# A change to a kernel

A Trainium2 kernel in raw Bass. Each change is traced through the code before it is run; then its result is given, and at the end why.

## The inputs

The reference program's inputs, by name, type and shape:

~~~text
x: float32 [128, 128, 128]
adj: float32 [128, 128]
L0_gnn_Wg0: float32 [128, 128]
L0_gnn_bg0: float32 [128]
L0_gnn_Wg1: float32 [128, 128]
L0_gnn_bg1: float32 [128]
L0_gnn_Wih: float32 [4, 512, 128]
L0_gnn_Whh: float32 [4, 512, 128]
L0_gnn_bih: float32 [4, 512]
L0_gnn_bhh: float32 [4, 512]
L1_gnn_W: float32 [128, 384]
L2_gnn_W1: float32 [256, 128]
L2_gnn_b1: float32 [256]
L2_gnn_g1: float32 [256]
L2_gnn_be1: float32 [256]
L2_gnn_W2: float32 [128, 256]
L2_gnn_b2: float32 [128]
L2_gnn_g2: float32 [128]
L2_gnn_be2: float32 [128]
L3_gnn_W: float32 [3, 128, 128]
L3_gnn_bias: float32 [128]
~~~

## The kernel

This version passes the check below. Parts that the changes do not touch are left out, as marked.

~~~python
from contextlib import ExitStack
import concourse.bass as bass
from concourse import mybir
ALU = mybir.AluOpType
ACT = mybir.ActivationFunctionType
AX = mybir.AxisListType
F32 = mybir.dt.float32
F32R = mybir.dt.float32r
BF16 = mybir.dt.bfloat16
P = 128
EPS = 1e-5
MASKED = -1e30
LANES = 3
LB = 8
LC = LB * P
HALF = LC // 2
GB = 4
GC = GB * P
HEADS = 4
DH = P // HEADS
VW = 2 * DH
SKIPS = 4
I, F, G, O = range(4)
SP_ORDER = """
load_0 load_1 load_2
"""
PE_ORDER = """
# ... lines 28 to 32 left out
ACT_ORDER = """
# ... lines 34 to 41 left out
DVE_ORDER = """
# ... lines 43 to 51 left out
POOL_ORDER = """
# ... lines 53 to 56 left out
def order_of(text):
    return [(w[:w.index("_")].rstrip("0123456789"),
             int(w[:w.index("_")].lstrip("abcdefghijklmnopqrstuvwxyz") or 0),
             int(w[w.index("_") + 1]), w.count("'")) for w in text.split()]
def lstm_steps():
    steps = [(1, 0, 0, P, (I, G, O)), (1, 0, 1, P, (I, G, O))]
    for p in range(2, SKIPS + 1):
        for t in range(p):
            steps.append((p, t, None, P // p, (I, G, O) if t == 0 else (I, G, F, O)))
    return steps
def wait_if(eng, sem, value):
    if not (isinstance(value, int) and value <= 0):
        eng.wait_ge(sem, value)
def gnn_stack(nc, x_sbd, adj, adjT, Wg0, bg0, Wg1, bg1, WihT, WhhT, bih, bhh, Wqkv, W1T, b1, g1, be1,
              W2T, b2, g2, be2, W3, bias3, out_tbd):
    B = x_sbd.shape[1]
    UNITS = B // LB
    GROUPS = B // GB
    STEPS = lstm_steps()
    NSTEP = len(STEPS)
    NGATE = sum(len(s[4]) for s in STEPS)
    NLATER = sum(s[1] > 0 for s in STEPS)
# ... lines 79 to 81 left out
    BEHIND = 2
    PEEL = BEHIND + 1
    FULL = UNITS // LANES
    def exists(lane, rr):
        return rr >= 0 and rr * LANES + lane < UNITS
    def units_of(lane):
        return (UNITS - lane + LANES - 1) // LANES
    def cycles(eng, order, do):
        for k in range(PEEL):
            for at, (_, _, lane, late) in enumerate(order):
                if exists(lane, k - late):
                    do(at, k - late, k)
        with eng.Fori(PEEL, FULL) as k:
            for at, (_, _, lane, late) in enumerate(order):
                do(at, k - late if late else k, k)
        for k in range(FULL, FULL + PEEL + 1):
            for at, (_, _, lane, late) in enumerate(order):
                if exists(lane, k - late):
                    do(at, k - late, k)
# ... lines 101 to 114 left out
    with ctx:
        def sb(name, cols, dt=F32):
            return ctx.enter_context(nc.sbuf_tensor(name, [P, cols], dt))
        def sem(name):
            return ctx.enter_context(nc.semaphore(name))
        def lane_sems(name):
            return [sem(f"{name}_{s}") for s in range(LANES)]
        banks = ctx.enter_context(nc.psum_tensor("banks", [P, 8, 512], F32))
# ... lines 123 to 127 left out
            def __init__(self, whole, at=0):
                self.whole, self.at = whole, at
            def take(self, cols):
                self.at += cols
                assert self.at <= self.whole.shape[1], (self.at, self.whole.shape)
                return self.whole[:, self.at - cols:self.at]
        def pair(pool, cols):
            return (pool.take(cols), pool.take(cols))
        def cut(hl, a, b):
            return (hl[0][:, a:b], hl[1][:, a:b])
        c = Area(consts)
        ident = c.take(P)
        gcn_bias0 = c.take(P)
        gcn_bias1 = c.take(P)
        out_bias = c.take(1)
        lstm_bias = c.take(SKIPS * 4)
        bias_parts = c.take(2 * SKIPS * 4)
        minus_half = c.take(2 * LB)
        bn_cols = c.take(16)
        bn_work = c.take(32)
        small = [c.take(6 * LB + 6 * LB) for _ in range(LANES)]
        rden = c.take(GB * HEADS)
        maxes = c.take(GB * HEADS)
# ... lines 151 to 155 left out
        r = Area(early.enter_context(nc.sbuf_tensor("early_rounded", [P, LANES * 4 * LC + 2 * (7 * 4 + 3) * P],
# ... lines 157 to 159 left out
        mid_r = [mid_h[lane][0] for lane in range(LANES)]
        h_r = [mid_h[lane][1] for lane in range(LANES)]
        x_r = h_r
        wih_r = pair(r, SKIPS * 4 * P)
        whh_r = pair(r, (SKIPS - 1) * 4 * P)
        wg0_r, wg1_r, adjT_r = pair(r, P), pair(r, P), pair(r, P)
        hs_r = mid_r
        f = Area(early.enter_context(nc.sbuf_tensor("early_scratch", [P, LANES * 9 * HALF], F32)))
        x_in = [f.take(LC) for _ in range(LANES)]
        h_f = [f.take(LC) for _ in range(LANES)]
        gate_all = [f.take(4 * HALF) for _ in range(LANES)]
        gate_f = [[g[:, j * HALF:(j + 1) * HALF] for j in range(4)] for g in gate_all]
        tmp = [g[:, 0:LC] for g in gate_all]
        cell_f = [f.take(HALF) for _ in range(LANES)]
        hs_f = [g[O] for g in gate_f]
        w = Area(xs_all)
# ... lines 176 to 194 left out
        rm = Area(mid.enter_context(nc.sbuf_tensor("attention_rounded", [P, 20 * GC], F32R)))
        xT_r, q_r = pair(rm, GC), pair(rm, GC)
        kd_r = [pair(rm, HEADS * GC) for _ in range(2)]
        fm = Area(mid.enter_context(nc.sbuf_tensor("attention_scratch", [P, 18 * GC], F32)))
# ... lines 199 to 217 left out
        x2_away = nc.dram_tensor("x2_away", [P, B, P], F32, kind="Internal").ap()
# ... lines 219 to 226 left out
        x_loaded = lane_sems("x_loaded")
        x_hi, x_lo = lane_sems("x_hi"), lane_sems("x_lo")
        gcn_sums = lane_sems("gcn_sums")
        gcn_biased = lane_sems("gcn_biased")
        gcn_hi, gcn_lo = lane_sems("gcn_hi"), lane_sems("gcn_lo")
        gate_sums = lane_sems("gate_sums")
        gates_open = lane_sems("gates_open")
        cell_parts = lane_sems("cell_parts")
        cells = lane_sems("cells")
        cell_tanh = lane_sems("cell_tanh")
        states = lane_sems("states")
        states_hi, states_lo = lane_sems("states_hi"), lane_sems("states_lo")
        h_turned = lane_sems("h_turned")
        norm_work = lane_sems("norm_work")
        variances, rstds = lane_sems("variances"), lane_sems("rstds")
        x1_kept = lane_sems("x1_kept")
        def mm3(pe, out, wt, mv, start=True, stop=True):
            pe.matmul(out, wt[0], mv[0], start=start, stop=False)
            pe.matmul(out, wt[1], mv[0], start=False, stop=False)
            return pe.matmul(out, wt[0], mv[1], start=False, stop=stop)
        def f32(ap):
            return ap.bitcast(F32)
        def by_batch(ap, n):
            return ap.rearrange("q (b t) -> q b t", b=n)
        def windows(ap, step):
            p, t, half, nw, _ = step
            if half is not None:
                return ap[:, half * HALF:(half + 1) * HALF]
            return by_batch(ap, LB)[:, :, 0:nw * p].rearrange("q b (w p) -> q b w p", p=p)[:, :, :, t]
        def step_cols(step):
            return HALF if step[2] is not None else LB * step[3]
        def like_windows(ap, step):
            n = step_cols(step)
            return ap[:, 0:n] if step[2] is not None else ap[:, 0:n].rearrange("q (b w) -> q b w", b=LB)
        SETS = {step[0:3]: at % 2 for at, step in enumerate(order_of(PE_ORDER))}
        assert len(SETS) % 2 == 0
        def bank_set(what, n, lane):
            return SETS[(what, n, lane)]
        def bank(which, n):
            return banks[:, 4 * which + n, :]
        def ln_cols(s, nb):
            t = small[s]
            st = t[:, 0:6 * nb].rearrange("q (b k) -> q b k", k=6)
            rest = [t[:, 6 * LB + j * LB:6 * LB + j * LB + nb] for j in range(6)]
            return st, rest
        def ln_statistics(dve, y, s, nb, work, base, done, negate=False):
            st, (d, m2, q, mean, var, _) = ln_cols(s, nb)
            for b in range(nb):
                ins = nc.vector.bn_stats(st[:, b, :], y[:, b * P:(b + 1) * P])
            ins.then_inc(work, 1)
            dve.wait_ge(work, base + 1)
            nc.vector.tensor_tensor(d, st[:, :, 1], st[:, :, 4], ALU.subtract)
            nc.vector.scalar_tensor_tensor(out=m2, in0=st[:, :, 2], scalar=P * EPS, in1=st[:, :, 5],
                                           op0=ALU.add, op1=ALU.add).then_inc(work, 1)
            dve.wait_ge(work, base + 2)
            nc.vector.scalar_tensor_tensor(out=q, in0=d, scalar=0.25, in1=d, op0=ALU.mult, op1=ALU.mult)
            nc.vector.scalar_tensor_tensor(out=mean, in0=d, scalar=-0.5 if negate else 0.5, in1=st[:, :, 4],
                                           op0=ALU.mult, op1=ALU.subtract if negate else ALU.add).then_inc(work, 1)
            dve.wait_ge(work, base + 3)
            nc.vector.scalar_tensor_tensor(out=var, in0=m2, scalar=1.0 / P, in1=q,
                                           op0=ALU.mult, op1=ALU.add).then_inc(done, 1)
        def ln_moments(pool, s, nb, work, base, done):
            st, (d, m2, q, mean, var, half) = ln_cols(s, nb)
            pool.wait_ge(work, base + 1)
            nc.gpsimd.tensor_tensor(d, st[:, :, 1], st[:, :, 4], ALU.subtract)
            nc.gpsimd.tensor_tensor(m2, st[:, :, 2], st[:, :, 5], ALU.add).then_inc(work, 1)
            pool.wait_ge(work, base + 2)
# ... lines 294 to 296 left out
            nc.gpsimd.tensor_tensor(q, half, half, ALU.mult)
            nc.gpsimd.tensor_tensor(mean, st[:, :, 4], half, ALU.subtract).then_inc(work, 1)
            pool.wait_ge(work, base + 4)
            nc.gpsimd.tensor_tensor(var, m2, q, ALU.add).then_inc(done, 1)
        def ln_sums(y, s, nb):
            st, _ = ln_cols(s, nb)
            for b in range(nb):
                ins = nc.vector.bn_stats(st[:, b, :], y[:, b * P:(b + 1) * P])
            return ins
        def ln_rstd(s, nb):
            _, (_, _, _, _, var, rstd) = ln_cols(s, nb)
            return nc.gpsimd.tensor_tensor(rstd, var, minus_half[:, 0:nb], ALU.pow)
        def ln_apply(dst, y, s, nb):
            _, (_, _, _, mean, _, rstd) = ln_cols(s, nb)
            for b in range(nb):
                ins = nc.vector.tensor_scalar(dst[:, b * P:(b + 1) * P], y[:, b * P:(b + 1) * P],
                                              mean[:, b:b + 1], rstd[:, b:b + 1], ALU.subtract, ALU.mult)
            return ins
        xg_copied, x_turned, xT_hi, xT_lo = sem("xg_copied"), sem("x_turned"), sem("xT_hi"), sem("xT_lo")
# ... lines 316 to 324 left out
        ATT_WORK = 6
        LN_WORK = 4
# ... lines 327 to 345 left out
        NCONV, NLSTM = 5, 6
        def key_block(ap, h):
            return ap.rearrange("q (b h j) -> q b h j", b=GB, h=HEADS)[h * DH:(h + 1) * DH, :, h, :]
        def xcols(g, n=GC):
            if isinstance(g, int):
                return xs_all[:, g * n:(g + 1) * n]
            return xs_all[:, bass.ds(g * n, n)]
        def round_batches(rr, lane):
            first = rr * (LANES * LB) + lane * LB
            return slice(first, first + LB) if isinstance(first, int) else bass.ds(first, LB)
        block = ctx.enter_context(nc.Block())
        @block.sync
        def _(sp):
            def load(dst, src, sem=weights_in):
                sp.dma_start(dst, src).then_inc(sem, 16)
# ... lines 361 to 365 left out
            ORDER = order_of(SP_ORDER)
            def do(at_event, rr, k):
                what, n, lane, _ = ORDER[at_event]
                if what == "load":
                    wait_if(sp, norm_work[lane], rr * 5 - 3)
                    sp.dma_start(by_batch(x_in[lane], LB), x_sbd[:, round_batches(rr, lane), :])\
                      .then_inc(x_loaded[lane], 16)
            cycles(sp, ORDER, do)
# ... lines 374 to 382 left out
            def rows(g):
                return slice(g * GB, g * GB + GB) if isinstance(g, int) else bass.ds(g * GB, GB)
            def put_away(g):
                sp.wait_ge(x2_kept, g + 1)
                sp.dma_start(x2_away[:, rows(g), :], by_batch(x2_f, GB)).then_inc(x2_stored, 16)
            put_away(0)
            with sp.Fori(1, GROUPS) as g:
                put_away(g)
            def fetch(g, u):
                if isinstance(g, int) and g == 0:
                    sp.wait_ge(x2_stored, 16 * GROUPS)
                    sp.wait_ge(bn1_done, 2 * GROUPS)
                wait_if(sp, ln3_work, (g - 2) * LN_WORK + 1)
                sp.dma_start(by_batch(x2_back[u], GB), x2_away[:, rows(g), :]).then_inc(x2_loaded[u], 16)
            def put(g, u):
                sp.wait_ge(out_ready, g + 1)
                sp.dma_start(out_tbd[:, rows(g), :], by_batch(o_f[u], GB)).then_inc(out_stored[u], 16)
            for g in range(3):
                fetch(g, g % 2)
# ... lines 402 to 410 left out
        LATE = 5 + 1 + 6
        @block.gpsimd
        def _(pool):
            nc.gpsimd.memset(ident, 0.0).then_inc(ident_zero, 1)
            nc.gpsimd.memset(minus_half, -0.5).then_inc(pow_ready, 1)
            nc.gpsimd.memset(ones_sq, 1.0).then_inc(ones_made, 1)
# ... lines 417 to 419 left out
            for n, (name, (hi, lo)) in enumerate(splits[:3]):
                pool.wait_ge(weights_hi, n + 1)
                nc.gpsimd.tensor_tensor(lo, raw[name], f32(hi), ALU.subtract).then_inc(weights_lo, 1)
            pool.wait_ge(pow_ready, 1)
            ORDER = order_of(POOL_ORDER)
            def do(at_event, rr, k):
# ... lines 426 to 430 left out
                if what == "low":
                    p, t = STEPS[n][0:2]
                    src, dst = (h_f[lane], h_r[lane]) if t == p - 1 else (hs_f[lane], hs_r[lane])
                    view = windows if t == p - 1 else like_windows
                    pool.wait_ge(states_hi[lane], rr * (NSTEP - 1) + n + 1)
                    nc.gpsimd.tensor_tensor(view(dst[1], STEPS[n]), view(src, STEPS[n]), f32(view(dst[0], STEPS[n])),
                                            ALU.subtract).then_inc(states_lo[lane], 1)
                if what == "statistics":
                    pool.wait_ge(variances[lane], rr + 1)
                    ln_rstd(lane, LB).then_inc(rstds[lane], 1)
            cycles(pool, ORDER, do)
            pool.wait_ge(late_weights_in, 16 * LATE)
# ... lines 443 to 447 left out
            def do(what, part, g, place):
# ... lines 449 to 462 left out
                if what == "x2_low":
                    pool.wait_ge(x2_hi, g + 1)
                    nc.gpsimd.tensor_tensor(x2_r[1], x2_f, f32(x2_r[0]), ALU.subtract).then_inc(x2_lo, 1)
            def prepare():
                for part in kd_r[1]:
                    nc.gpsimd.memset(f32(part), 0.0).then_inc(k_zeros, 1)
                for v in vals:
                    nc.gpsimd.memset(v, 1.0).then_inc(v_ones, 1)
                pool.wait_ge(hat_work_done, 4)
                nc.gpsimd.tensor_tensor(hat_work[:, 5:6], hat_work[:, 4:5], minus_half[:, 0:1], ALU.pow)\
                  .then_inc(hat_pow, 1)
            def split_late_weights():
                for n, (name, (hi, lo)) in enumerate(splits2):
                    pool.wait_ge(late_hi, n + 1)
                    nc.gpsimd.tensor_tensor(lo, raw2[name], f32(hi), ALU.subtract).then_inc(late_lo, 1)
            groups(pool, [("add", 0, 3), ("rstd", 0, 3), ("copy", 0, 0), ("x2_low", 0, 3)], do, pairs=3)
            pool.wait_ge(bn_var, 1)
            nc.gpsimd.tensor_tensor(bn_work[:, 8:10], bn_work[:, 6:8], minus_half[:, 0:2], ALU.pow)\
              .then_inc(bn_rstd, 1)
            def second_pass(i, u):
                g = i * 2 + u
                pool.wait_ge(aggb_hi, g + 1)
                nc.gpsimd.tensor_tensor(agg_r[u][1], xcols(g), f32(agg_r[u][0]), ALU.subtract).then_inc(aggb_lo, 1)
            def hidden_low(i, u):
                g = i * 2 + u
                pool.wait_ge(hid_hi, g * 2 + 2)
                nc.gpsimd.tensor_tensor(hid_r[u][1][:, GC:2 * GC], hid_f[1], f32(hid_r[u][0][:, GC:2 * GC]),
                                        ALU.subtract).then_inc(hid_lo, 1)
            second_pass(0, 0)
            with pool.Fori(0, GROUPS // 2 - 1) as i:
# ... lines 493 to 502 left out
            def do(what, part, g, place):
# ... lines 504 to 506 left out
                if what == "third_low":
                    pool.wait_ge(x3_hi, g + 1)
                    nc.gpsimd.tensor_tensor(x3_r[place][1], x3_f[place], f32(x3_r[place][0]), ALU.subtract)\
                      .then_inc(x3_lo, 1)
                if what == "fourth":
# ... lines 512 to 519 left out
        def _(act):
            def copy(dst, src):
                return nc.scalar.activation(dst, src, ACT.Copy)
# ... lines 523 to 528 left out
            act.wait_ge(rowsum_product, 1)
            copy(gcn_bias0, bank(0, 0)[:, 0:P]).then_inc(bias0_made, 1)
            act.wait_ge(lstm_weights_in, 16 * NLSTM)
            for name, (hi, _) in splits[3:]:
                copy(hi, raw[name]).then_inc(weights_hi, 1)
            act.wait_ge(consts_made, 1)
            ORDER = order_of(ACT_ORDER)
            def do(at_event, rr, k):
                what, n, lane, _ = ORDER[at_event]
                if what == "split":
                    act.wait_ge(x_loaded[lane], rr * 16 + 16)
                    copy(x_r[lane][0], x_in[lane]).then_inc(x_hi[lane], 1)
                if what == "gcn":
                    for half in range(2):
                        cols = slice(half * HALF, (half + 1) * HALF)
                        at = 2 * n + half
                        if n == 0:
                            act.wait_ge(gcn_sums[lane], rr * 8 + at + 1)
                            copy(mid_r[lane][0][:, cols], bank(bank_set(what, n, lane), half)).then_inc(gcn_hi[lane], 1)
                        elif n == 1:
                            act.wait_ge(gcn_biased[lane], rr * 4 + half + 1)
                            nc.scalar.activation(h_r[lane][0][:, cols], tmp[lane][:, cols], ACT.Relu)\
                              .then_inc(gcn_hi[lane], 1)
                        elif n == 2:
                            act.wait_ge(gcn_biased[lane], rr * 4 + 2 + half + 1)
                            copy(mid_r[lane][0][:, cols], tmp[lane][:, cols]).then_inc(gcn_hi[lane], 1)
                        else:
                            act.wait_ge(gcn_sums[lane], rr * 8 + at + 1)
                            nc.scalar.activation(h_r[lane][0][:, cols], bank(bank_set(what, n, lane), 2 + half), ACT.Relu)\
                              .then_inc(gcn_hi[lane], 1)
                if what == "gates":
                    step = STEPS[n]
                    cols = step_cols(step)
                    if n:
                        act.wait_ge(states[lane], rr * NSTEP + n)
                    for j, gate in enumerate(step[4]):
                        act.wait_ge(gate_sums[lane], rr * NGATE + gate_at[n] + j + 1)
                        at = (step[0] - 1) * 4 + gate
                        nc.scalar.activation(gate_f[lane][gate][:, 0:cols],
                                             bank(bank_set("lstm", n, lane), gate)[:, 0:cols],
                                             ACT.Tanh if gate == G else ACT.Sigmoid,
                                             bias=lstm_bias[:, at:at + 1]).then_inc(gates_open[lane], 1)
                if what == "tanh":
                    cols = step_cols(STEPS[n])
                    act.wait_ge(cells[lane], rr * NSTEP + n + 1)
                    nc.scalar.activation(gate_f[lane][G][:, 0:cols], cell_f[lane][:, 0:cols], ACT.Tanh)\
                      .then_inc(cell_tanh[lane], 1)
            cycles(act, ORDER, do)
            def do(what, part, g, place):
                if what == "turned":
                    act.wait_ge(x_turned, g + 1)
                    wait_if(act, v_sums, g)
                    copy(xT_r[0], banks[:, 4, :]).then_inc(xT_hi, 1)
# ... lines 582 to 586 left out
                if what == "keys":
                    act.wait_ge(k_sums, g + 1)
                    if isinstance(g, int) and g < 2:
                        act.wait_ge(k_zeros if g else k0_zeros, 2)
                    wait_if(act, scores, (g - 1) * GB)
                    for h in range(HEADS):
                        copy(key_block(kd_r[place][0], h), by_batch(banks[h * DH:(h + 1) * DH, 4, :], GB))\
                            .then_inc(k_hi, 1)
                if what == "queries":
# ... lines 596 to 620 left out
            def hidden(i, u):
                g = i * 2 + u
                for m in range(2):
                    act.wait_ge(w1b_sums, g * 2 + m + 1)
                    wait_if(act, hid_lo, g * 2)
                    nc.scalar.activation(hid_f[m], banks[:, 2 * u + m, :], ACT.Relu, bias=bn_work[:, 14 + m:15 + m],
                                         scale=bn_work[:, 10 + m:11 + m]).then_inc(hid_kept, 1)
            def second_sums(i, u):
                g = i * 2 + u
                act.wait_ge(w2_sums, g + 1)
                copy(xcols(g), banks[:, 4 + u, :]).then_inc(z_kept, 1)
            def hidden_pair(i):
                hidden(i, 1)
                second_sums(i, 0)
                hidden(i + 1, 0)
                second_sums(i, 1)
# ... lines 637 to 672 left out
        def _(dve):
            dve.wait_ge(lstm_weights_in, 16 * NLSTM)
            dve.wait_ge(ident_one, 1)
            nc.vector.tensor_tensor(lstm_bias, bias_parts[:, 0:4 * SKIPS], bias_parts[:, 4 * SKIPS:8 * SKIPS], ALU.add)
            nc.vector.tensor_copy(ident_bf[:, :], ident)
            for b in range(GB):
                ins = nc.vector.tensor_scalar(mask[:, b * P:(b + 1) * P], raw["adj"], 0.0, MASKED,
                                              ALU.is_equal, ALU.mult)
            ins.then_inc(consts_made, 1)
            for n, (name, (hi, lo)) in enumerate(splits[3:]):
                dve.wait_ge(weights_hi, n + 4)
                nc.vector.tensor_tensor(lo, raw[name], f32(hi), ALU.subtract).then_inc(lstm_weights_lo, 1)
            dve.wait_ge(bias0_made, 1)
            ORDER = order_of(DVE_ORDER)
            def do(at_event, rr, k):
                what, n, lane, _ = ORDER[at_event]
                if what == "gcn":
                    for half in range(2):
                        cols = slice(half * HALF, (half + 1) * HALF)
                        at = 2 * n + half
                        if n == 0:
                            dve.wait_ge(gcn_hi[lane], rr * 8 + at + 1)
                            nc.vector.tensor_tensor(mid_r[lane][1][:, cols], bank(bank_set(what, n, lane), half),
                                                    f32(mid_r[lane][0][:, cols]), ALU.subtract)\
                              .then_inc(gcn_lo[lane], 1)
                        elif n == 1 or n == 2:
                            dve.wait_ge(gcn_sums[lane], rr * 8 + at + 1)
                            bias = (gcn_bias0 if n == 1 else gcn_bias1).unsqueeze(1).broadcast_to([P, LB // 2, P])
                            nc.vector.tensor_tensor(
                                by_batch(tmp[lane][:, cols], LB // 2),
                                by_batch(bank(bank_set(what, n, lane), (2 if n == 1 else 0) + half), LB // 2), bias,
                                ALU.add)\
                              .then_inc(gcn_biased[lane], 1)
                            dve.wait_ge(gcn_hi[lane], rr * 8 + at + 1)
                            dst = (h_r if n == 1 else mid_r)[lane]
                            nc.vector.scalar_tensor_tensor(
                                out=dst[1][:, cols], in0=tmp[lane][:, cols], scalar=0.0,
                                in1=f32(dst[0][:, cols]), op0=ALU.max if n == 1 else ALU.add,
                                op1=ALU.subtract).then_inc(gcn_lo[lane], 1)
                        else:
                            dve.wait_ge(gcn_hi[lane], rr * 8 + at + 1)
                            nc.vector.scalar_tensor_tensor(
                                out=h_r[lane][1][:, cols], in0=bank(bank_set(what, n, lane), 2 + half), scalar=0.0,
                                in1=f32(h_r[lane][0][:, cols]), op0=ALU.max, op1=ALU.subtract)\
                              .then_inc(gcn_lo[lane], 1)
                if what == "cell":
                    step = STEPS[n]
                    p, t, _, _, gates = step
                    cols = step_cols(step)
                    gi, gf, gg, go = (gate_f[lane][q][:, 0:cols] for q in range(4))
                    cell = cell_f[lane][:, 0:cols]
                    at = rr * NGATE + gate_at[n]
                    dve.wait_ge(gates_open[lane], at + 2)
                    if t == 0:
                        nc.vector.tensor_tensor(cell, gi, gg, ALU.mult).then_inc(cells[lane], 1)
                    else:
                        later = rr * NLATER + sum(q[1] > 0 for q in STEPS[:n])
                        nc.vector.tensor_tensor(gi, gi, gg, ALU.mult)
                        dve.wait_ge(gates_open[lane], at + 3)
                        nc.vector.tensor_tensor(cell, gf, cell, ALU.mult).then_inc(cell_parts[lane], 1)
                        dve.wait_ge(cell_parts[lane], later + 1)
                        nc.vector.tensor_tensor(cell, cell, gi, ALU.add).then_inc(cells[lane], 1)
                if what == "hidden":
                    step = STEPS[n]
                    p, t, _, _, gates = step
                    last = t == p - 1
                    if n == 0:
                        wait_if(dve, x1_kept[lane], rr)
                    src = h_f[lane] if last else hs_f[lane]
                    dst = h_r[lane] if last else hs_r[lane]
                    view = (lambda a: windows(a, step)) if last else (lambda a: like_windows(a, step))
                    dve.wait_ge(cell_tanh[lane], rr * NSTEP + n + 1)
                    nc.vector.tensor_tensor(view(src), like_windows(gate_f[lane][O], step),
                                            like_windows(gate_f[lane][G], step), ALU.mult).then_inc(states[lane], 1)
                    if n == NSTEP - 1:
                        return
                    dve.wait_ge(states[lane], rr * NSTEP + n + 1)
                    nc.vector.tensor_copy(view(dst[0]), view(src)).then_inc(states_hi[lane], 1)
                if what == "residual":
                    for half in range(2):
                        cols = slice(half * HALF, (half + 1) * HALF)
                        dve.wait_ge(h_turned[lane], rr * 2 + half + 1)
                        nc.vector.tensor_tensor(h_f[lane][:, cols], x_in[lane][:, cols],
                                                bank(bank_set(what, n, lane), half), ALU.add)\
                          .then_inc(norm_work[lane], 1)
                if what == "statistics":
                    dve.wait_ge(norm_work[lane], rr * 5 + 2)
                    ln_statistics(dve, h_f[lane], lane, LB, norm_work[lane], rr * 5 + 2, variances[lane])
                if what == "norm":
                    dve.wait_ge(rstds[lane], rr + 1)
                    at = rr * LANES + lane
                    ln_apply(xcols(at, LC), h_f[lane], lane, LB).then_inc(x1_kept[lane], 1)
            cycles(dve, ORDER, do)
            for lane in range(LANES):
                dve.wait_ge(x1_kept[lane], units_of(lane))
            for part in kd_r[0]:
                nc.vector.memset(f32(part), 0.0).then_inc(k0_zeros, 1)
            dve.wait_ge(late_weights_in, 16 * LATE)
            dve.wait_ge(adjk_made, 3)
            nc.vector.tensor_tensor(nadj, nadj, ident, ALU.add)
            nc.vector.tensor_tensor(nadjT, nadjT, ident, ALU.add).then_inc(hat_work_done, 1)
            dve.wait_ge(hat_work_done, 1)
            nc.vector.tensor_reduce(out=hat_work[:, 0:1], in_=nadj, axis=AX.X, op=ALU.add)
            nc.vector.tensor_reduce(out=hat_work[:, 1:2], in_=nadjT, axis=AX.X, op=ALU.add)
            nc.vector.tensor_tensor(diag, nadj, ident, ALU.mult).then_inc(hat_work_done, 1)
            dve.wait_ge(hat_work_done, 2)
            nc.vector.tensor_reduce(out=hat_work[:, 2:3], in_=diag, axis=AX.X, op=ALU.add)
            nc.vector.tensor_tensor(hat_work[:, 3:4], hat_work[:, 0:1], hat_work[:, 1:2], ALU.add)\
              .then_inc(hat_work_done, 1)
            dve.wait_ge(hat_work_done, 3)
            nc.vector.tensor_tensor(hat_work[:, 4:5], hat_work[:, 3:4], hat_work[:, 2:3], ALU.subtract)\
              .then_inc(hat_work_done, 1)
            def do(what, part, g, place):
                if what == "turned":
                    dve.wait_ge(xT_hi, g + 1)
                    nc.vector.tensor_tensor(xT_r[1], banks[:, 4, :], f32(xT_r[0]), ALU.subtract).then_inc(xT_lo, 1)
                if what == "keys":
                    dve.wait_ge(k_hi, g * HEADS + HEADS)
                    for h in range(HEADS):
                        hi, lo = (key_block(kd_r[place][j], h) for j in range(2))
                        ins = nc.vector.tensor_tensor(lo, by_batch(banks[h * DH:(h + 1) * DH, 4, :], GB), f32(hi),
                                                      ALU.subtract)
                    ins.then_inc(k_lo, 1)
                if what == "queries":
                    dve.wait_ge(q_hi, g + 1)
                    nc.vector.scalar_tensor_tensor(out=q_r[1], in0=banks[:, 5, :], scalar=DH ** -0.5, in1=f32(q_r[0]),
                                                   op0=ALU.mult, op1=ALU.subtract).then_inc(q_lo, 1)
                    if isinstance(g, int) and g == 0:
                        finish_hat()
# ... lines 802 to 808 left out
                if what == "soft":
                    dve.wait_ge(scores, g * GB + part + 1)
                    score = banks[:, part % 2, :].rearrange("q (h j) -> q h j", h=HEADS)
                    largest = maxes[:, part * HEADS:(part + 1) * HEADS]
                    nc.vector.tensor_reduce(out=largest, in_=score, axis=AX.X, op=ALU.max).then_inc(row_max, 1)
                    dve.wait_ge(row_max, g * GB + part + 1)
                    wait_if(dve, prob_turned, (g - 1) * GB + part + 1)
                    nc.vector.tensor_tensor(prob[part].rearrange("q (h j) -> q h j", h=HEADS), score,
                                            largest.unsqueeze(2).broadcast_to([P, HEADS, P]),
                                            ALU.subtract).then_inc(shifted, 1)
                if what == "divide":
                    dve.wait_ge(att_turned, g + 1)
# ... lines 821 to 840 left out
                if what == "agg_low":
                    dve.wait_ge(agg_kept, g + 1)
                    nc.vector.tensor_tensor(agg_r[0][1], banks[:, 4, :], f32(agg_r[0][0]), ALU.subtract)\
                      .then_inc(agg_lo, 1)
                if what == "stats":
                    dve.wait_ge(w1_sums, g * 2 + part + 1)
                    at = part * GROUPS * 6 + g * 6
                    dst = bn1_stats[:, at:at + 6] if isinstance(at, int) else bn1_stats[:, bass.ds(at, 6)]
                    nc.vector.bn_stats(dst, banks[:, 5, :]).then_inc(bn1_done, 1)
            def finish_hat():
                dve.wait_ge(hat_pow, 1)
                nc.vector.tensor_scalar(diag, ident, hat_work[:, 5:6], None, ALU.mult).then_inc(hat_work_done, 1)
                nc.vector.tensor_scalar(nadjT, nadjT, hat_work[:, 5:6], None, ALU.mult).then_inc(hat_work_done, 1)
                dve.wait_ge(hat_work_done, 6)
                dve.wait_ge(hat_product, 1)
                nc.vector.tensor_tensor(raw2["hatT"], nadjT, banks[:, 0, 0:P], ALU.mult).then_inc(hat_turned, 1)
# ... lines 857 to 864 left out
            nc.vector.tensor_tensor(bn_work[:, 4:6], mv[:, :, 0], bn_cols[:, 0:2], ALU.add).then_inc(bn_work_done, 1)
            nc.vector.tensor_scalar(bn_work[:, 6:8], mv[:, :, 1], EPS, None, ALU.add).then_inc(bn_var, 1)
            dve.wait_ge(bn_work_done, 2)
            nc.vector.tensor_tensor(bn_work[:, 12:14], bn_cols[:, 0:2], bn_work[:, 4:6], ALU.subtract)\
              .then_inc(bn_work_done, 1)
            dve.wait_ge(bn_rstd, 1)
# ... lines 871 to 878 left out
            def agg_high(i, u):
                g = i * 2 + u
                wait_if(dve, w1b_sums, (g - 2) * 2 + 2)
                nc.vector.tensor_copy(agg_r[u][0], xcols(g)).then_inc(aggb_hi, 1)
            def hidden_parts(i, u):
                g = i * 2 + u
                wait_if(dve, w2_sums, g - 1)
                for m in range(2):
                    cols = slice(m * GC, (m + 1) * GC)
                    dve.wait_ge(hid_kept, g * 2 + m + 1)
                    nc.vector.tensor_copy(hid_r[u][0][:, cols], hid_f[m]).then_inc(hid_hi, 1)
                dve.wait_ge(hid_hi, g * 2 + 2)
                nc.vector.tensor_tensor(hid_r[u][1][:, 0:GC], hid_f[0], f32(hid_r[u][0][:, 0:GC]), ALU.subtract)\
                  .then_inc(hid_lo, 1)
            def second_stats(i, u):
                g = i * 2 + u
                dve.wait_ge(z_kept, g + 1)
                at = g * 6
                dst = bn2_stats[:, at:at + 6] if isinstance(at, int) else bn2_stats[:, bass.ds(at, 6)]
                nc.vector.bn_stats(dst, xcols(g)).then_inc(bn2_done, 1)
            agg_high(0, 0)
# ... lines 900 to 921 left out
            nc.vector.tensor_tensor(bn_work[:, 4:5], bn_work[:, 0:1], bn_cols[:, 6:7], ALU.add)\
              .then_inc(bn_work_done, 1)
            nc.vector.tensor_scalar(bn_work[:, 6:7], bn_work[:, 1:2], EPS, None, ALU.add).then_inc(bn_var, 1)
            dve.wait_ge(bn_work_done, 8)
            nc.vector.tensor_tensor(bn_work[:, 12:13], bn_cols[:, 6:7], bn_work[:, 4:5], ALU.subtract)\
              .then_inc(bn_work_done, 1)
            dve.wait_ge(bn_rstd, 2)
# ... lines 929 to 934 left out
            def do(what, part, g, place):
# ... lines 936 to 947 left out
                if what == "mixed":
                    at = part * 3 * P
                    dve.wait_ge(mixed_hi, g * GB + part + 1)
                    nc.vector.tensor_tensor(mix_r[1][:, at:at + 3 * P], banks[:, 2 + part, 0:3 * P],
                                            f32(mix_r[0][:, at:at + 3 * P]), ALU.subtract).then_inc(mixed_lo, 1)
                if what == "fourth":
                    dve.wait_ge(o_turned, g + 1)
# ... lines 955 to 960 left out
        def _(pe):
            def banks_free(event, k):
                at, back = event, 0
                for _ in range(2 * len(ORDER)):
                    at -= 2
                    if at < 0:
                        at, back = at + len(ORDER), back + 1
                    what, n, lane, late = ORDER[at]
                    rr = k - (late + back)
                    if isinstance(rr, int) and not exists(lane, rr):
                        continue
                    if what == "lstm":
                        pe.wait_ge(gates_open[lane], rr * NGATE + gate_at[n] + len(STEPS[n][4]))
                    elif what == "residual":
                        pe.wait_ge(norm_work[lane], rr * 5 + 2)
                    elif n in (0, 3):
                        pe.wait_ge(gcn_lo[lane], rr * 8 + 2 * n + 2)
                    else:
                        pe.wait_ge(gcn_biased[lane], rr * 4 + 2 * n)
                    return
            pe.wait_ge(weights_in, 16 * NCONV)
            pe.matmul(bank(0, 0)[:, 0:P], raw["bg0"], raw["adjT"], start=True, stop=True).then_inc(rowsum_product, 1)
            pe.wait_ge(weights_lo, 3)
            pe.wait_ge(ident_one, 1)
            pe.wait_ge(bias0_made, 1)
            ORDER = order_of(PE_ORDER)
            def do(at_event, rr, k):
                what, n, lane, _ = ORDER[at_event]
                banks_of = bank_set(what, n, lane)
                if what == "gcn":
                    for half in range(2):
                        out = bank(banks_of, (0, 2, 0, 2)[n] + half)
                        if half == 0:
                            banks_free(at_event, k)
                        if n == 0:
                            pe.wait_ge(x_lo[lane], rr + 1)
                        else:
                            pe.wait_ge(gcn_hi[lane], rr * 8 + 2 * (n - 1) + half + 1)
                            pe.wait_ge(gcn_lo[lane], rr * 8 + 2 * (n - 1) + half + 1)
                        if n == 1:
                            ins = mm3(pe, out, wg0_r, cut(mid_r[lane], half * HALF, (half + 1) * HALF))
                        else:
                            src = (x_r, None, h_r, mid_r)[n][lane]
                            moving = wg1_r if n == 2 else adjT_r
                            for b in range(LB // 2):
                                at = half * HALF + b * P
                                ins = mm3(pe, out[:, b * P:(b + 1) * P], cut(src, at, at + P), moving)
                        ins.then_inc(gcn_sums[lane], 1)
                if what == "lstm":
                    step = STEPS[n]
                    p, t, _, _, gates = step
                    banks_free(at_event, k)
                    if n < 2:
                        pe.wait_ge(gcn_hi[lane], rr * 8 + 7 + n)
                        pe.wait_ge(gcn_lo[lane], rr * 8 + 7 + n)
                    if n == 0 and isinstance(rr, int) and rr == 0:
                        pe.wait_ge(lstm_weights_lo, 3)
                    inputs = [windows(h_r[lane][j], step) for j in range(2)]
                    if t == 0 and n > 1:
                        pe.wait_ge(states_lo[lane], rr * (NSTEP - 1) + n)
                    for gate in gates:
                        out = like_windows(bank(banks_of, gate), step)
                        at = ((p - 1) * 4 + gate) * P
                        ins = mm3(pe, out, cut(wih_r, at, at + P), inputs, stop=(t == 0))
                        if t == 0:
                            ins.then_inc(gate_sums[lane], 1)
                    if t:
                        pe.wait_ge(states_lo[lane], rr * (NSTEP - 1) + n)
                        carried = [like_windows(hs_r[lane][j], step) for j in range(2)]
                        for gate in gates:
                            at = ((p - 2) * 4 + gate) * P
                            mm3(pe, like_windows(bank(banks_of, gate), step), cut(whh_r, at, at + P), carried,
                                start=False).then_inc(gate_sums[lane], 1)
                if what == "residual":
                    banks_free(at_event, k)
                    pe.wait_ge(states[lane], rr * NSTEP + NSTEP)
                    for half in range(2):
                        for b in range(LB // 2):
                            at = half * HALF + b * P
                            ins = pe.transpose(bank(banks_of, half)[:, b * P:(b + 1) * P], h_f[lane][:, at:at + P], ident)
                        ins.then_inc(h_turned[lane], 1)
            cycles(pe, ORDER, do)
            for lane in range(LANES):
                pe.wait_ge(x1_kept[lane], units_of(lane))
            ATTENTION = [("score", 1, 1), ("first", 1, 4), ("score", 2, 1), ("aggregate", 0, 3), ("attended", 0, 2), ("values", 0, 1), ("turn", 0, 0), ("probT", 0, 1), ("score", 3, 1), ("keys", 0, 0), ("first", 0, 3), ("attend", 0, 1), ("probT", 1, 1), ("probT", 2, 1), ("queries", 0, 0), ("attend", 1, 1), ("probT", 3, 1), ("attend", 2, 1), ("attend", 3, 1), ("score", 0, 0)]
            BANK = {"turn": 4, "keys": 4, "aggregate": 4, "queries": 5, "values": 5, "first": 5}
            LEFT = {"turn": xT_lo, "keys": k_lo, "aggregate": agg_lo, "queries": q_lo, "values": v_kept,
                    "first": bn1_done}
            def bank_free(what, part, g):
                at = [v[0:2] for v in ATTENTION].index((what, part))
                behind = ATTENTION[at][2]
                for _ in range(8 * len(ATTENTION)):
                    at -= 1
                    if at < 0:
                        at, behind = at + len(ATTENTION), behind - 1
                    user, half, late = ATTENTION[at]
                    if BANK.get(user) != BANK[what]:
                        continue
                    before = g + (behind - late)
                    if isinstance(before, int) and not 0 <= before < GROUPS:
                        continue
                    pe.wait_ge(LEFT[user], before * 2 + (half + 1) if user == "first" else before + 1)
                    return
            def do(what, part, g, place):
                if what == "turn":
                    pe.wait_ge(xg_copied, g + 1)
                    bank_free(what, part, g)
                    for b in range(GB):
                        ins = pe.transpose(banks[:, 4, b * P:(b + 1) * P], xg[:, b * P:(b + 1) * P], ident)
                    ins.then_inc(x_turned, 1)
                if what == "keys":
# ... lines 1072 to 1101 left out
                if what == "probT":
                    pe.wait_ge(exps, g * GB + part + 1)
                    wait_if(pe, probT_kept, g * GB + part - 1)
                    for h in range(HEADS):
                        ins = pe.transpose(banks[:, 2 + part % 2, h * P:(h + 1) * P],
                                           prob[part][:, h * P:(h + 1) * P], ident)
                    ins.then_inc(prob_turned, 1)
                if what == "attend":
# ... lines 1110 to 1119 left out
                if what == "attended":
                    pe.wait_ge(att_kept, g * 2 + 2)
                    for j in range(2):
                        for b in range(GB):
                            ins = pe.transpose(banks[:, 6 + j, b * P:(b + 1) * P], attT[j][:, b * P:(b + 1) * P],
                                               ident)
                    ins.then_inc(att_turned, 1)
                if what == "aggregate":
# ... lines 1128 to 1140 left out
            def first_again(i, u):
                g = i * 2 + u
                pe.wait_ge(aggb_lo, g + 1)
                for m in range(2):
                    wait_if(pe, hid_kept, (g - 2) * 2 + m + 1)
                    mm3(pe, banks[:, 2 * u + m, :], cut(w1_r, m * P, (m + 1) * P), agg_r[u]).then_inc(w1b_sums, 1)
            def second_layer(i, u):
                g = i * 2 + u
                pe.wait_ge(hid_lo, g * 2 + 2)
                wait_if(pe, z_kept, g - 1)
                out = banks[:, 4 + u, :]
                mm3(pe, out, cut(w2_r, 0, P), cut(hid_r[u], 0, GC), stop=False)
                mm3(pe, out, cut(w2_r, P, 2 * P), cut(hid_r[u], GC, 2 * GC), start=False).then_inc(w2_sums, 1)
# ... lines 1154 to 1196 left out
_INS = ['x', 'adj', 'adjT', 'Wg0', 'bg0', 'Wg1', 'bg1', 'WihT', 'WhhT', 'bih', 'bhh', 'Wqkv', 'W1T', 'b1', 'g1', 'be1',
        'W2T', 'b2', 'g2', 'be2', 'W3', 'bias3']
def kernel(x, adj, L0_gnn_Wg0, L0_gnn_bg0, L0_gnn_Wg1, L0_gnn_bg1, L0_gnn_Wih, L0_gnn_Whh, L0_gnn_bih, L0_gnn_bhh,
# ... lines 1200 to 1204 left out
    def gate_columns(a):
        return np.asarray(a).reshape(SKIPS * 4, P).T
    def halves(a):
        return np.asarray(a).reshape(2, P).T
# ... lines 1209 to 1223 left out
    for name in _INS:
        a = np.ascontiguousarray(laid[name])
        arrays[f"in_{name}_dram"] = a
        args.append(nc.dram_tensor(f"in_{name}_dram", a.shape, mybir.dt.from_np(a.dtype), kind="ExternalInput").ap())
    shape = laid['x'].shape
    args.append(nc.dram_tensor("out_dram", shape, F32, kind="ExternalOutput").ap())
# ... lines 1230 to 1233 left out
~~~

## The check

Each version is built for the chip and then run in the instruction-level simulator with its race detector on. The run must end, and the outputs must be finite and agree with the reference within bounds. A version can fail by a data race, a semaphore race, a deadlock, NaN or inf, wrong values, a read of memory that it has not written, or a refusal by the build. The simulator fills memory that was never written with NaN and refuses most reads of bytes that still belong to an earlier tile.

## Change 1, to the kernel above

~~~diff
--- before.py
+++ after.py
@@ -248,16 +248,20 @@
             return ap.bitcast(F32)
         def by_batch(ap, n):
             return ap.rearrange("q (b t) -> q b t", b=n)
+        def by_time(ap):
+            return ap.rearrange("q (t b) -> q t b", b=LB)
+        def batch_major(ap):
+            return ap.rearrange("q (t b) -> q b t", b=LB)
         def windows(ap, step):
             p, t, half, nw, _ = step
             if half is not None:
                 return ap[:, half * HALF:(half + 1) * HALF]
-            return by_batch(ap, LB)[:, :, 0:nw * p].rearrange("q b (w p) -> q b w p", p=p)[:, :, :, t]
+            return by_time(ap)[:, 0:nw * p, :].rearrange("q (w p) b -> q w p b", p=p)[:, :, t, :]
         def step_cols(step):
             return HALF if step[2] is not None else LB * step[3]
         def like_windows(ap, step):
             n = step_cols(step)
-            return ap[:, 0:n] if step[2] is not None else ap[:, 0:n].rearrange("q (b w) -> q b w", b=LB)
+            return ap[:, 0:n] if step[2] is not None else by_time(ap[:, 0:n])
         SETS = {step[0:3]: at % 2 for at, step in enumerate(order_of(PE_ORDER))}
         assert len(SETS) % 2 == 0
         def bank_set(what, n, lane):
@@ -554,7 +558,9 @@
                             copy(mid_r[lane][0][:, cols], tmp[lane][:, cols]).then_inc(gcn_hi[lane], 1)
                         else:
                             act.wait_ge(gcn_sums[lane], rr * 8 + at + 1)
-                            nc.scalar.activation(h_r[lane][0][:, cols], bank(bank_set(what, n, lane), 2 + half), ACT.Relu)\
+                            batches = slice(half * (LB // 2), (half + 1) * (LB // 2))
+                            nc.scalar.activation(batch_major(h_r[lane][0])[:, batches, :],
+                                                 by_batch(bank(bank_set(what, n, lane), 2 + half), LB // 2), ACT.Relu)\
                               .then_inc(gcn_hi[lane], 1)
                 if what == "gates":
                     step = STEPS[n]
@@ -711,9 +717,11 @@
                                 op1=ALU.subtract).then_inc(gcn_lo[lane], 1)
                         else:
                             dve.wait_ge(gcn_hi[lane], rr * 8 + at + 1)
+                            batches = slice(half * (LB // 2), (half + 1) * (LB // 2))
                             nc.vector.scalar_tensor_tensor(
-                                out=h_r[lane][1][:, cols], in0=bank(bank_set(what, n, lane), 2 + half), scalar=0.0,
-                                in1=f32(h_r[lane][0][:, cols]), op0=ALU.max, op1=ALU.subtract)\
+                                out=batch_major(h_r[lane][1])[:, batches, :],
+                                in0=by_batch(bank(bank_set(what, n, lane), 2 + half), LB // 2), scalar=0.0,
+                                in1=f32(batch_major(h_r[lane][0])[:, batches, :]), op0=ALU.max, op1=ALU.subtract)\
                               .then_inc(gcn_lo[lane], 1)
                 if what == "cell":
                     step = STEPS[n]
@@ -1011,8 +1019,8 @@
                     p, t, _, _, gates = step
                     banks_free(at_event, k)
                     if n < 2:
-                        pe.wait_ge(gcn_hi[lane], rr * 8 + 7 + n)
-                        pe.wait_ge(gcn_lo[lane], rr * 8 + 7 + n)
+                        pe.wait_ge(gcn_hi[lane], rr * 8 + 8)
+                        pe.wait_ge(gcn_lo[lane], rr * 8 + 8)
                     if n == 0 and isinstance(rr, int) and rr == 0:
                         pe.wait_ge(lstm_weights_lo, 3)
                     inputs = [windows(h_r[lane][j], step) for j in range(2)]
@@ -1036,8 +1044,8 @@
                     pe.wait_ge(states[lane], rr * NSTEP + NSTEP)
                     for half in range(2):
                         for b in range(LB // 2):
-                            at = half * HALF + b * P
-                            ins = pe.transpose(bank(banks_of, half)[:, b * P:(b + 1) * P], h_f[lane][:, at:at + P], ident)
+                            state = batch_major(h_f[lane])[:, half * (LB // 2) + b, :]
+                            ins = pe.transpose(bank(banks_of, half)[:, b * P:(b + 1) * P], state, ident)
                         ins.then_inc(h_turned[lane], 1)
             cycles(pe, ORDER, do)
             for lane in range(LANES):
~~~

### Trace

1. The hunks, in diff order.
 - Helpers: `by_time` and `batch_major` are new. `windows` and `like_windows` for steps with `half is None` now address columns as (t b) instead of (b t). They touch h_r, h_f, hs_r, hs_f, gate_f and the PSUM banks as seen by the LSTM steps.
 - ACT `gcn` n = 3: writes `batch_major(h_r[lane][0])[:, batches, :]` from `bank(.., 2 + half)`, then increments gcn_hi.
 - DVE `gcn` n = 3: writes the same pattern in h_r[lane][1], reads the bank and h_r[lane][0], then increments gcn_lo.
 - PE `lstm` n < 2: both waits become `rr * 8 + 8`.
 - PE `residual`: the transpose reads `batch_major(h_f[lane])[:, half * (LB // 2) + b, :]`. The semaphores (h_turned) and the banks are as before.

2. Helper shapes. LB = 8, P = 128, LC = 1024, HALF = 512. `by_time` of 1024 columns is [q, 128, 8], with element (t, b) at column 8t + b. For p = 2, nw = 64: the slice 0:128 splits to [q, 64, 2, 8], and picking t gives [q, 64, 8] with steps 16 and 1. `like_windows` on n = 512 gives [q, 64, 8]. For p = 3, nw = 42: times 0:126, giving [q, 42, 8]; n = 336 gives [q, 42, 8]. For p = 4, nw = 32: n = 256, [q, 32, 8]. Input, output and carried shapes agree, and the flat `[:, 0:cols]` uses in `gates`, `cell` and `tanh` are elementwise over the same n columns. Times 126 and 127 keep at p = 3 the state they have after p = 2, in both layouts.

3. Legality of the n = 3 operands. ACT writes [q, 4, 128] with steps 1 and 8 into an F32R SBUF tensor, from a PSUM bank seen as [q, 4, 128] by `by_batch(bank, 4)`. Dim 0 remains the partition step and later dims remain inside the row. DVE takes one PSUM tensor input (in0) and one SBUF input (in1), which is within its limit. The bitcast in `f32(...)` keeps the element size. The matmul moving operand with a strided window already existed in the form `[:, :, :, t]`.

4. Does ACT's n = 3 half 0 write now hit h_r columns that PE still reads for n = 2 half 1? Half 0 writes columns 8t + b for b in 0..3, spread over all 1024 columns, while n = 2 half 1 reads `cut(h_r, 512 + b * P, ...)`. ACT waits `gcn_sums[lane] >= rr * 8 + at + 1` with at = 6, so 7 at rr = 0. The increments run n = 0: 1, 2; n = 1: 3, 4; n = 2: 5, 6; n = 3: 7, 8. They sit on matmuls, and the Trainium skill's TensorE page says matmuls start and complete in program order. Value 7 therefore means that n = 2 half 1 has finished reading. DVE's write to h_r[1] follows gcn_hi >= 7, which ACT posts after that wait. Ordered for both parts.

5. DVE's n = 1 half 1 reads h_r[0] columns 512.. and posts gcn_lo 4. PE n = 2 half 1 waits `gcn_lo >= rr * 8 + 2 * 1 + 1 + 1` = 4 before its matmuls, so ACT's wide write at gcn_sums 7 is behind that read as well.

6. Within n = 3, ACT half 1 writes columns 8t + 4..7 of h_r[0] while DVE half 0 may be reading columns 8t + 0..3. These are 4-byte elements at distinct columns, so no byte is shared. The PSUM banks are 2 and 3 of the set, hence different banks.

7. PE's LSTM waits. Step 0 reads `h_r[:, 0:512]`, which is times 0..63 of all eight batches, and so needs both n = 3 halves. gcn_hi and gcn_lo each reach 8 per round: ACT's `gcn` event posts 7 and 8 inside one `for half` loop, and DVE does likewise. At rr = 0 the wait is for 8, at rr = 1 for 16, both final totals of the round. Can raising 7 to 8 make a cycle? The eighth increments depend on PE's gcn n = 3 half 1, issued in the same PE event as half 0, and on nothing from the LSTM step. No cycle arises.

8. Hidden step 0. DVE writes h_f[:, 0:512], then h_r[0][:, 0:512]. Could the gcn n = 3 half 1 write of ACT still be landing there? PE had waited for gcn_hi and gcn_lo of 8 before making gate sums, and this DVE write follows cell_tanh, which descends from those sums. Step 1's PE read of columns 512..1023 is disjoint from it. The deeper steps have every window in one layout, read and written by the same `windows` function.

9. Residual, PE side, rr = 0. After `pe.wait_ge(states[lane], rr * NSTEP + NSTEP)`, half 0 runs four transposes reading batches 0..3, columns 8t + 0..3. The last one posts h_turned = 1. Half 1 then runs four transposes reading batches 4..7, columns 8t + 4..7 for t = 0..127; for t = 0..63 these are columns 4..7, 12..15, up to 508..511. The last posts h_turned = 2.

10. Residual, DVE side. The lines are `dve.wait_ge(h_turned[lane], rr * 2 + half + 1)` and `nc.vector.tensor_tensor(h_f[lane][:, cols], x_in[lane][:, cols], bank(...), ALU.add)`. For half 0 the wait is for 1 and the output is h_f columns 0..511, all of them. Is there anything that holds this write behind the half 1 transposes? The same event has no other wait, and the value 1 comes from half 0's last transpose. PE goes on to half 1 with no wait between the halves.

11. Overlap in bytes: DVE half 0 overwrites columns 4..7, 12..15, ..., 508..511, which PE half 1 reads for batches 4..7. In the old layout PE half 1 read columns 512..1023 and DVE half 0 wrote 0..511, so a threshold of 1 was enough. Now a write and a read of the same SBUF bytes on two engines have no order. At rr = 1 the thresholds are 3 and 4 with the same overlap; the last round and all three lanes are alike. DVE half 1 waits for 2 and is ordered, but it comes after the damage.

12. Does another semaphore imply order? The state writes are earlier than both accesses. norm_work is posted after DVE's write, and PE only waits on it in `banks_free` for later events. Neither puts half 1's reads before DVE's half 0 write.

13. Remaining places. `statistics` and `norm` read h_f in batch order, as the residual writes it. The next round's `x_r` rewrite is batch-major and is read batch-major in n = 0. The next round's h_f writes wait on x1_kept. The transposed state itself takes a [P, 128] view with step 8 and yields batch-major columns in the bank, matching x_in, so the intended values are right. The left-out tails of the engine order texts do not alter the h_turned waits inside the residual event.

14. Weighing. The layout is consistent in value, the new operands look legal, and the LSTM waits were raised correctly. The residual threshold was not raised: the half 0 add may write h_f columns that the half 1 transposes are still reading. The missing order exists on every schedule, so a race detector should report it in the first residual. Wrong values for batches 4..7 would be only a consequence. The forecast is a data race on h_f.

Verdict before the run: it fails with a data race (chance of passing: 4 in 100).

### Result

The version failed with a data race.

~~~text
RaceCondition: Single-core race (core 0)
WRITE(early_scratch) without proper synchronization with prior op READ(early_scratch) which is PE instruction #531, but this WRITE is only synchronized with PE instructions through #530.
Prior Instruction I-7699 :  PE Matmult out=[dt.float32@banks_set+512:[[4096, 128], [1, 128]]] in=[dt.float32@consts_set:[[1024, 128], [1, 128]], dt.float32@early_scratch_set+3076:[[13824, 128], [8, 128]]] start_tensor_calc=True stop_tensor_calc=True is_transpose=True tile_size=(128, 128) tile_position=(0, 0) 
Current Instruction I-3884 : DVE TensorTensor wait:S[h_turned_0]>=1 out=[dt.float32@early_scratch_set+3072:[[13824, 128], [1, 512]]] in=[dt.float32@early_scratch_set:[[13824, 128], [1, 512]], dt.float32@banks_set:[[4096, 128], [1, 512]]] op=AluOpType.add  update:S[norm_work_0]++1
~~~

## Trying a fix

Steps 10 and 11 found it. The DVE add, on `S[h_turned_0]>=1`, covers PE through #530; transpose #531 starts at +3076, four columns into the write at +3072 with step 8: batch 4. A repair must hold the half 0 add until `rr * 2 + 2`.

~~~diff
--- before.py
+++ after.py
@@ -760,5 +760,5 @@
                     for half in range(2):
                         cols = slice(half * HALF, (half + 1) * HALF)
-                        dve.wait_ge(h_turned[lane], rr * 2 + half + 1)
+                        dve.wait_ge(h_turned[lane], rr * 2 + 2)
                         nc.vector.tensor_tensor(h_f[lane][:, cols], x_in[lane][:, cols],
                                                 bank(bank_set(what, n, lane), half), ALU.add)\
~~~

Both adds now follow the last transpose of half 1, so every read of `h_f` by PE precedes the overwrite, in each lane and round. No deadlock should arise: PE has no wait between the halves, and its increments are unchanged. The second wait repeats the first value harmlessly. The `gcn` and LSTM orders hold when recounted, and the element orders agree. What remains is a fault later in the run, which the stop at the first residual may have hidden. Chance of passing: 91 in 100.

The patched version passed the check.

The run confirms that raising the half 0 threshold cures the race on `h_f`, and that no second fault lay behind it in the simulator; the patched version was not run on a chip. The order is not more than needed, since each half 1 transpose reads bytes that the half 0 add overwrites. Given up is the overlap of that add with the half 1 transposes. The layout of the change stays whole, and the printed code shows no other place to mend.

## Why change 1 failed

The deciding rule, from the message and the code, is that a write must be ordered after every earlier read of its bytes by another engine, here by a semaphore wait. Before the change half 1 read `h_f[lane][:, at:at + P]` from column 512 up, so the lower threshold was enough.

A chip would be exposed too: the Trainium skill's architecture overview says that engines run in parallel and that unsynchronised access to the same memory is a real hazard. Batches 4..7 could be transposed from overwritten state (not run).

The trace in hindsight. The forecast of a data race on `h_f` was right, and steps 9 to 11 decided it. The recounts of steps 4, 5 and 7 hold: `gcn_sums` 7 for ACT's n = 3 half 0, `gcn_lo` 4 for PE's n = 2 half 1, and 8 for the LSTM steps. The patched version differs from the failing one in the residual wait alone, so its pass settles, for the simulator, the doubts of steps 3 to 8 about strided operands, the wide n = 3 writes and the raised LSTM waits. Step 13 touched the left-out order texts, but the finding did not rest on them.

To carry over. When a change of layout makes a half's columns interleave over the whole buffer, recheck every per-half semaphore threshold guarding a read or a write of that buffer, since the accesses of the other half may now touch the same bytes.
